# Residual top-2 mixture of experts with conditioned RMS-normed gating

A Trainium2 kernel in Tile, and a series of changes to it. Each change is traced through the code, then its result is given.

The kernel adds to `x` a top-2 mixture of eight three-layer experts over 4096 tokens, held as 128 partitions by 32 tokens. `first_part` and `second_part` compute gate scores, and part A (tokens `i` 0 to 7 of each partition) is routed first to fill eight expert tiles of 128 rows. The generator `rest()` routes part B, mostly on the Vector engine, in slices that `routing` and `finish` issue inside the early steps, while `table()` issues its one-hot matmuls at the head of those steps and in `finish`. Each `step` is a software pipeline: it gathers rows and gate weights by indirect DMA, runs `layer1`, `layer2` and `layer3` on successive tiles, and adds the result into `out` with an accumulating DMA. Tracked dependencies order reads and writes of tiles, explicit edges chain the accumulating DMAs, and a `tc.Switch` on `nextra` handles the variable number of last tiles.

## The reference

~~~python
import numpy as np
import jax
import jax.numpy as jnp
def _softmax(x, axis=-1):
    return jax.nn.softmax(x, axis=axis)
def _gelu(x):
    return jax.nn.gelu(x, approximate=True)
def _silu(x):
    return jax.nn.silu(x)
def _sigmoid(x):
    return jax.nn.sigmoid(x)
def _layernorm(x, axis=-1, eps=1e-05):
    m = jnp.mean(x, axis=axis, keepdims=True)
    v = jnp.var(x, axis=axis, keepdims=True)
    return (x - m) / jnp.sqrt(v + eps)
def _scatter_add(tgt, idx, src, axis=0):
    return tgt.at[idx].add(src)
def _segment_sum(src, seg, n):
    return jax.ops.segment_sum(src, seg, n)
kernel_name = 'mk_cond_resid_d1_seqx_r4_8c6c49'
def setup_inputs(seed: int=0):
    np.random.seed(seed)
    _w = jnp.asarray
    def _rec_inputs():
        import jax
        import jax.numpy as jnp
        _rk = jax.random.key(seed)
        x = -0.0002928 + 1 * jax.random.normal(jax.random.fold_in(_rk, 1), (64, 64, 256), jnp.float32)
        _lenS = 64 - jax.random.randint(jax.random.fold_in(_rk, 7), (64,), 0, max(1, 64 // 4) + 1, jnp.int32)
        _lenS2 = 64 - jax.random.randint(jax.random.fold_in(_rk, 8), (64,), 0, max(1, 64 // 4) + 1, jnp.int32)
        cond_256 = -0.106481 + 1.03144 * jax.random.normal(jax.random.fold_in(_rk, 11), (64, 64), jnp.float32)
        return (x, cond_256)
    x, cond_256 = _rec_inputs()
    def _L0_cond_setup():
        import jax, jax.numpy as jnp
        import numpy as np
        TOP_K = 2
        EPS = 1e-06
        B, S, H, G, E, M = (2, 512, 256, 64, 8, 512)
        key = jax.random.key(seed)
        ks = jax.random.split(key, 16)
        s_h = 1.0 / np.sqrt(H)
        s_g = 1.0 / np.sqrt(G)
        s_m = 1.0 / np.sqrt(M)
        return {'x': jax.random.normal(ks[0], (B, S, H), jnp.float32), 'genre_embed': jax.random.normal(ks[1], (B, 1, G), jnp.float32), 'rms_w': jnp.ones((H,), jnp.float32), 'wg_W': jax.random.normal(ks[2], (H, E), jnp.float32) * s_h, 'wg_b': jnp.zeros((E,), jnp.float32), 'gg_W': jax.random.normal(ks[3], (G, E), jnp.float32) * s_g, 'gg_b': jnp.zeros((E,), jnp.float32), 'W1': jax.random.normal(ks[4], (E, H, M), jnp.float32) * s_h, 'b1': jnp.zeros((E, M), jnp.float32), 'W2': jax.random.normal(ks[5], (E, M, M), jnp.float32) * s_m, 'b2': jnp.zeros((E, M), jnp.float32), 'W3': jax.random.normal(ks[6], (E, M, H), jnp.float32) * s_m, 'b3': jnp.zeros((E, H), jnp.float32)}
    _L0_cond_all = _L0_cond_setup()
    _L0_cond_in = {k: v for k, v in _L0_cond_all.items() if k in ('rms_w', 'wg_W', 'wg_b', 'gg_W', 'gg_b', 'W1', 'b1', 'W2', 'b2', 'W3', 'b3')}
    del _L0_cond_all
    return {'x': x, 'cond_256': cond_256, 'L0_cond_rms_w': _L0_cond_in['rms_w'], 'L0_cond_wg_W': _L0_cond_in['wg_W'], 'L0_cond_wg_b': _L0_cond_in['wg_b'], 'L0_cond_gg_W': _L0_cond_in['gg_W'], 'L0_cond_gg_b': _L0_cond_in['gg_b'], 'L0_cond_W1': _L0_cond_in['W1'], 'L0_cond_b1': _L0_cond_in['b1'], 'L0_cond_W2': _L0_cond_in['W2'], 'L0_cond_b2': _L0_cond_in['b2'], 'L0_cond_W3': _L0_cond_in['W3'], 'L0_cond_b3': _L0_cond_in['b3']}
def reference(x, cond_256, L0_cond_rms_w, L0_cond_wg_W, L0_cond_wg_b, L0_cond_gg_W, L0_cond_gg_b, L0_cond_W1, L0_cond_b1, L0_cond_W2, L0_cond_b2, L0_cond_W3, L0_cond_b3):
    import jax
    import jax.numpy as jnp
    def _L0_cond_ref(x, genre_embed, rms_w, wg_W, wg_b, gg_W, gg_b, W1, b1, W2, b2, W3, b3):
        import jax, jax.numpy as jnp
        import numpy as np
        TOP_K = 2
        EPS = 1e-06
        E = W1.shape[0]
        var = jnp.mean(x * x, axis=-1, keepdims=True)
        xn = rms_w * (x * jax.lax.rsqrt(var + EPS))
        gate = xn @ wg_W + wg_b + (genre_embed @ gg_W + gg_b)
        gate_w = jax.nn.softmax(gate, axis=-1)
        topk_w, topk_i = jax.lax.top_k(gate_w, TOP_K)
        cw = jnp.sum(jax.nn.one_hot(topk_i, E, dtype=x.dtype) * topk_w[..., None], axis=-2)
        h1 = jax.nn.relu(jnp.einsum('bsh,ehm->bsem', x, W1) + b1)
        h2 = jax.nn.relu(jnp.einsum('bsem,emn->bsen', h1, W2) + b2)
        out_e = jnp.einsum('bsen,enh->bseh', h2, W3) + b3
        return jnp.einsum('bseh,bse->bsh', out_e, cw)
    x = x + _L0_cond_ref(x, cond_256[:, None, :], L0_cond_rms_w, L0_cond_wg_W, L0_cond_wg_b, L0_cond_gg_W, L0_cond_gg_b, L0_cond_W1, L0_cond_b1, L0_cond_W2, L0_cond_b2, L0_cond_W3, L0_cond_b3)
    return x
_drawn_inputs = setup_inputs
def setup_inputs(seed=0):
    import zlib
    import numpy as np
    out = dict(_drawn_inputs(seed))
    spreads = {'L0_cond_rms_w': (1.0, 0.2),
     'L0_cond_wg_b': (0.0, 0.1),
     'L0_cond_gg_b': (0.0, 0.1),
     'L0_cond_b1': (0.0, 0.32),
     'L0_cond_b2': (0.0, 0.1),
     'L0_cond_b3': (0.0, 0.1)}
    factors = {}
    for name, (base, spread) in spreads.items():
        noise = np.random.default_rng([zlib.crc32(name.encode()), seed]).standard_normal(out[name].shape)
        drawn = base * np.exp(spread * noise) if base else spread * noise
        out[name] = jnp.asarray(drawn.astype(out[name].dtype))
    for name, factor in factors.items():
        out[name] = (out[name] * factor).astype(out[name].dtype)
    return out
~~~

## The kernel

This version passes the check below.

~~~python
from contextlib import ExitStack
import concourse.bass as bass
import concourse.tile as tile
from concourse import mybir
from concourse.bass import ts
from concourse.masks import make_identity
from concourse._compat import with_exitstack
F32 = mybir.dt.float32
F16 = mybir.dt.float16
I32 = mybir.dt.int32
AF = mybir.ActivationFunctionType
ALU = mybir.AluOpType
AX = mybir.AxisListType
EPS = 1e-6
BIG = 3.0e38
@with_exitstack
def kernel_body(
    ctx: ExitStack,
    tc: tile.TileContext,
    x: bass.AP,
    cond: bass.AP,
    rms_w: bass.AP,
    wg_W: bass.AP,
    wg_b: bass.AP,
    gg_W: bass.AP,
    gg_b: bass.AP,
    W1: bass.AP,
    b1: bass.AP,
    W2: bass.AP,
    b2: bass.AP,
    W3: bass.AP,
    b3: bass.AP,
    out: bass.AP,
):
    nc = tc.nc
    V = nc.vector
    P = 128
    B, S, H = x.shape
    G = cond.shape[1]
    E, _, M = W1.shape
    NT = B * S
    NI = NT // P
    TPB = 4
    NG = NI // TPB
    HC = H // P
    MC = M // P
    REP = P // B
    TOPK = 2
    NA = 8
    GA = NA // TPB
    NB = NI - NA
    BT = 128
    NPAIR = NT * TOPK
    NREST = (NPAIR - TOPK * BT + E * (BT - 1)) // BT
    NSURE = (NPAIR - E * BT) // BT
    GC = 16
    NCH = TOPK * NI // GC
    xrows = x.rearrange("b s h -> (b s) h")
    orows = out.rearrange("b s h -> (b s) h")
    xr = xrows.rearrange("(p i) h -> p i h", p=P)
    our = orows.rearrange("(p i) h -> p i h", p=P)
    cwdA = tc.dram_tile([NT, E], F32, name="cwdA")
    cwdR = tc.dram_tile([NT, E], F32, name="cwdR")
    const = ctx.enter_context(tc.tile_pool(name="const", bufs=1))
    wall = ctx.enter_context(tc.tile_pool(name="wall", bufs=1))
    psum = ctx.enter_context(tc.tile_pool(name="psum", bufs=1, space=bass.MemoryType.PSUM))
    PB = [psum.tile([P, 512], F32, tag=f"pb{k}", name=f"pb{k}") for k in range(8)]
    def buf(pool, shape, name, dt=F32):
        return pool.tile(shape, dt, tag=name, name=name)
    rings = {}
    def ring(pool, shape, tag, bufs, b, dt=F32):
        if tag not in rings:
            rings[tag] = [buf(pool, shape, f"{tag}_{k}", dt) for k in range(bufs)]
        return rings[tag][b % bufs]
    rwT = const.tile([P, HC], F32, name="rwT")
    nc.scalar.dma_start(rwT, rms_w.rearrange("(c p) -> p c", p=P))
    wg_in = const.tile([P, HC, E], F32, name="wg_in")
    nc.scalar.dma_start(wg_in, wg_W.rearrange("(c p) e -> p c e", p=P))
    cond_sb = const.tile([B, G], F32, name="cond_sb")
    nc.scalar.dma_start(cond_sb, cond)
    gg_sb = const.tile([G + 2, E], F32, name="gg_sb")
    nc.scalar.dma_start(gg_sb[0:G, :], gg_W)
    nc.scalar.dma_start(gg_sb[G : G + 1, :], gg_b.unsqueeze(0))
    nc.scalar.dma_start(gg_sb[G + 1 : G + 2, :], wg_b.unsqueeze(0))
    vecs = const.tile([2 * E * MC, P], F32, name="vecs")
    b3_sb = const.tile([P, E, H], F32, name="b3_sb")
    w1a = wall.tile([P, E, HC, M], F32, name="w1a")
    w2a = wall.tile([P, E, MC, M], F32, name="w2a")
    w3a = wall.tile([P, E, MC, H], F32, name="w3a")
    big = wall.tile([P, NG - GA, TPB, H], F32, name="big")
    bigf = big.rearrange("p j k h -> p (j k h)")
    hid = wall.tile([P, 4, MC, BT], F32, name="hid")
    ident = const.tile([P, P], F32, name="ident")
    make_identity(nc, ident)
    ones = const.tile([P, P], F32, name="ones")
    nc.gpsimd.memset(ones, 1.0)
    rank = const.tile([P, E], F32, name="rank")
    nc.gpsimd.iota(rank, [[-1, E]], base=E, channel_multiplier=0, allow_small_or_imprecise_dtypes=True)
    tri = const.tile([P, P], F32, name="tri")
    nc.gpsimd.affine_select(
        out=tri, in_=ones, pattern=[[1, P]], compare_op=ALU.is_gt, fill=0.0, base=0, channel_multiplier=-1
    )
    seg = const.tile([P, E, NB], F32, name="seg")
    nc.gpsimd.memset(seg, 1.0)
    nc.gpsimd.memset(seg[:, :, 0:1], 0.0)
    segA = const.tile([P, E, NA], F32, name="segA")
    nc.gpsimd.memset(segA, 1.0)
    nc.gpsimd.memset(segA[:, :, 0:1], 0.0)
    iotx = const.tile([P, P, GC], F16, name="iotx")
    nc.gpsimd.iota(iotx, [[1, P], [0, GC]], base=0, channel_multiplier=0, allow_small_or_imprecise_dtypes=True)
    iot = const.tile([P, NREST], F32, name="iot")
    nc.gpsimd.iota(iot, [[1, NREST]], base=0, channel_multiplier=0, allow_small_or_imprecise_dtypes=True)
    OFFA = NT // 2 - 4
    assert OFFA % NI >= NA
    toka = const.tile([P, NA], F32, name="toka")
    nc.gpsimd.iota(toka, [[1, NA]], base=-OFFA, channel_multiplier=NI, allow_small_or_imprecise_dtypes=True)
    tokc = const.tile([P, NI], F32, name="tokc")
    nc.gpsimd.iota(tokc, [[1, NI]], base=-NT // 2, channel_multiplier=NI, allow_small_or_imprecise_dtypes=True)
    tokv = const.tile([P, NI], F32, name="tokv")
    tok16 = const.tile([P, NI], F16, name="tok16")
    idxA = const.tile([P, E], I32, name="idxA")
    idxR = const.tile([P, NREST], I32, name="idxR")
    ebt = const.tile([P, NREST], I32, name="ebt")
    nex = const.tile([P, 1], I32, name="nex")
    vT = const.tile([P, 2, E, MC], F32, name="vT")
    xin = [big[:, j % (NG - GA)] for j in range(NG)]
    def load_x(j):
        nc.sync.dma_start(xin[j], xr[:, ts(j, TPB), :])
    gx = ctx.enter_context(tc.tile_pool(name="gx", bufs=1))
    def t2(name, n, dt=F32):
        return buf(gx, [P, n], name, dt)
    def t3(name, n):
        return buf(gx, [P, n, E], name)
    def te(name, dt=F32):
        return buf(gx, [P, E], name, dt)
    cw8B = t3("cw8B", NI)
    warm, ggate = te("warm"), te("ggate")
    wg_sb = buf(gx, [P, HC, 32], "wg_sb")
    condT = buf(gx, [G + 2, B, REP], "condT")
    ss = t2("ss", NI)
    graw = t3("graw", NI)
    gTs = buf(gx, [P, TPB * P], "gTs")
    ohA = buf(gx, [P, P, GC], "hotA", F16)
    sqs = {"A": buf(gx, [P, H], "sqA", F16), "V": buf(gx, [P, H], "sqV", F16)}
    TB = [PB[k] for k in (0, 1, 2, 5)]
    def squares(i, eng):
        xi = xin[i // TPB][:, i % TPB, :]
        if eng == "A":
            nc.scalar.activation(sqs[eng], xi, AF.Square, accum_out=ss[:, i : i + 1])
        else:
            V.tensor_tensor_reduce(sqs[eng], xi, xi, 1.0, 0.0, ALU.mult, ALU.add, ss[:, i : i + 1])
    def turn(j, c, n, eng):
        tp, xTc = TB[n], hid[:, n].rearrange("p c t -> p (c t)")
        for k in range(TPB):
            nc.tensor.transpose(tp[:, ts(k, P)], xin[j][:, k, ts(c, P)], ident)
        if eng == "V":
            V.tensor_copy(xTc, tp)
        else:
            nc.scalar.copy(xTc, tp)
    def gates(c, bufs, bank=PB[3]):
        for q, n in enumerate(bufs):
            nc.tensor.matmul(
                bank[32 * q : 32 * q + 32, :],
                lhsT=wg_sb[:, c, :],
                rhs=hid[:, n].rearrange("p c t -> p (c t)"),
                start=(c == 0),
                stop=(c == HC - 1),
            )
    def upright(nq, bank=PB[3], dst=PB[4]):
        R = 32 * nq
        nc.scalar.copy(gTs[0:R, :], bank[0:R, :])
        gtp = dst[:, 0 : TPB * R].rearrange("p (k r) -> p k r", k=TPB)
        for k in range(TPB):
            nc.tensor.transpose(gtp[:, k], gTs[0:R, ts(k, P)], ident[0:R, 0:R])
        return gtp.rearrange("p k (q e) -> p q k e", q=nq)[:, :, :, 0:E]
    class Part:
        def __init__(self, z, i0, i1):
            self.i0, self.i1, self.n, self.z = i0, i1, i1 - i0, z
            n = self.n
            self.t = {a: t2(f"{a}{z}", n) for a in ("var", "root", "y", "t", "rstd", "m1", "m2", "top", "den", "d2")}
            self.gate, self.w = t3(f"gate{z}", n), t3(f"w{z}", n)
            self.oh, self.pr = (buf(gx, [P, TOPK, n, E], f"{a}{z}") for a in ("oh", "pr"))
            self.inc = buf(gx, [P, E, n], f"inc{z}")
            self.seg = segA if z == "A" else seg
            self.off = PB[6][:, 448 : 448 + 2 * E].rearrange("p (a e) -> p a e", a=2)
            self.cw8 = cw8B[:, i0:i1, :] if z == "B" else t3("cw8A", n)
        def over_e(self, t):
            return t.unsqueeze(2).to_broadcast([P, self.n, E])
        def over_i(self, t):
            return t.unsqueeze(1).to_broadcast([P, self.n, E])
        def norm(self):
            var, root, y, t, rstd = (self.t[a] for a in ("var", "root", "y", "t", "rstd"))
            V.tensor_scalar(var, ss[:, self.i0 : self.i1], 1.0 / H, EPS, ALU.mult, ALU.add)
            nc.scalar.activation(root, var, AF.Sqrt)
            V.reciprocal(y, root)
            V.tensor_tensor(t, var, y, ALU.mult)
            V.tensor_tensor(t, t, y, ALU.mult)
            V.tensor_scalar(t, t, -0.5, 1.5, ALU.mult, ALU.add)
            V.tensor_tensor(rstd, y, t, ALU.mult)
        def choose(self, raw):
            m1, m2, top = (self.t[a] for a in ("m1", "m2", "top"))
            gate, left, rstd = self.gate, self.pr[:, 0], self.t["rstd"]
            if raw is None:
                V.tensor_tensor(gate, graw[:, self.i0 : self.i1, :], self.over_e(rstd), ALU.mult)
            else:
                q = raw.shape[1]
                V.tensor_tensor(
                    gate.rearrange("p (q k) e -> p q k e", q=q),
                    raw,
                    self.over_e(rstd).rearrange("p (q k) e -> p q k e", q=q),
                    ALU.mult,
                )
            yield
            V.tensor_tensor(gate, gate, self.over_i(ggate), ALU.add)
            yield
            for k, (g, m) in enumerate(((gate, m1), (left, m2))):
                sc = self.oh[:, k]
                V.tensor_reduce(m, g, AX.X, ALU.max)
                yield
                if k == 0:
                    nc.gpsimd.tensor_tensor(self.w, gate, self.over_e(m1), ALU.subtract)
                V.tensor_tensor(sc, g, self.over_e(m), ALU.is_equal)
                yield
                V.tensor_tensor(sc, sc, self.over_i(rank), ALU.mult)
                yield
                V.tensor_reduce(top, sc, AX.X, ALU.max)
                yield
                V.tensor_tensor(sc, sc, self.over_e(top), ALU.is_equal)
                yield
                if k == 0:
                    V.scalar_tensor_tensor(left, sc, -BIG, gate, ALU.mult, ALU.add)
                    yield
        def count(self):
            mask = self.pr[:, 1].rearrange("p i e -> p (i e)").rearrange("p (e i) -> p e i", e=E)
            V.tensor_tensor(mask.rearrange("p e i -> p i e"), self.oh[:, 0], self.oh[:, 1], ALU.add)
            V.tensor_tensor_scan(
                self.inc.rearrange("p e i -> p (e i)"),
                self.seg.rearrange("p e i -> p (e i)"),
                mask.rearrange("p e i -> p (e i)"),
                0.0,
                ALU.mult,
                ALU.add,
            )
        def totals(self):
            cnt = self.inc[:, :, self.n - 1]
            nc.tensor.matmul(self.off[:, 0, :], lhsT=tri, rhs=cnt, start=True, stop=True)
            nc.tensor.matmul(self.off[:, 1, :], lhsT=ones, rhs=cnt, start=True, stop=True)
        def pick(self, dst, vals):
            V.tensor_tensor(self.pr, vals.unsqueeze(1).to_broadcast([P, TOPK, self.n, E]), self.oh, ALU.mult)
            with nc.allow_low_precision(reason="one term of the sum is not 0, and ranks are exact"):
                V.tensor_reduce(dst, self.pr, AX.X, ALU.add)
        def exps(self):
            d2 = self.t["d2"]
            nc.scalar.activation(self.w, self.w, AF.Exp)
            V.tensor_tensor(d2, self.t["m2"], self.t["m1"], ALU.subtract)
            nc.scalar.activation(d2, d2, AF.Exp)
        def weights(self):
            den, d2 = self.t["den"], self.t["d2"]
            V.tensor_reduce(den, self.w, AX.X, ALU.add)
            V.reciprocal(den, den)
            V.tensor_tensor(d2, d2, den, ALU.mult)
        def spread(self, cwd, cw8, i0):
            nc.gpsimd.tensor_tensor(self.cw8, self.oh[:, 0], self.over_e(self.t["den"]), ALU.mult)
            nc.gpsimd.tensor_tensor(self.w, self.oh[:, 1], self.over_e(self.t["d2"]), ALU.mult)
            nc.gpsimd.tensor_tensor(self.cw8, self.cw8, self.w, ALU.add)
            nc.gpsimd.dma_start(cwd.rearrange("(p i) e -> p i e", p=P)[:, i0 : i0 + cw8.shape[1], :], cw8)
    pA, pB = Part("A", 0, NA), Part("B", NA, NI)
    lo16A = t2("lo16A", GC, F16)
    mvA = buf(gx, [P, GC, E], "mvA", F16)
    totA = te("totA")
    sa, sb = t2("sa", NREST), t2("sb", NREST)
    def load_weights(e):
        nc.sync.dma_start(w1a[:, e], W1[e].rearrange("(c p) m -> p c m", p=P))
        nc.sync.dma_start(w2a[:, e], W2[e].rearrange("(c p) n -> p c n", p=P))
        nc.sync.dma_start(w3a[:, e], W3[e].rearrange("(c p) h -> p c h", p=P))
    fills = []
    def first_part():
        nc.scalar.activation(warm, ones[:, 0:E], AF.Sqrt)
        V.memset(wg_sb, 0.0)
        V.memset(condT[G : G + 2, :, :], 1.0)
        nc.gpsimd.memset(cw8B, 0.0)
        nc.gpsimd.dma_start(cwdA.rearrange("(p i) e -> p i e", p=P)[:, NA:NI, :], cw8B[:, NA:NI, :])
        for j in range(NG - GA):
            nc.sync.dma_start(xin[j], xr[:, ts(j, TPB), :])
        nc.sync.dma_start(vecs[0 : E * MC, :], b1.rearrange("e (c p) -> (e c) p", p=P))
        nc.sync.dma_start(vecs[E * MC : 2 * E * MC, :], b2.rearrange("e (c p) -> (e c) p", p=P))
        cps = PB[6][0:G, 0:B]
        nc.tensor.transpose(cps, cond_sb, ident[:B, :B])
        for c in range(HC):
            V.tensor_scalar(wg_sb[:, c, 0:E], wg_in[:, c, :], rwT[:, c : c + 1], None, ALU.mult)
        for q in range(REP):
            V.tensor_copy(condT[0:G, :, q], cps)
        turn(0, 0, 0, "V")
        turn(0, 1, 1, "A")
        gps = PB[6][:, 64 : 64 + E]
        nc.tensor.matmul(gps, lhsT=condT.rearrange("g b r -> g (b r)"), rhs=gg_sb, start=True, stop=True)
        for i in range(TPB):
            squares(i, "VVAA"[i])
        turn(1, 0, 2, "V")
        turn(1, 1, 3, "A")
        for i in range(TPB):
            squares(TPB + i, "VVAA"[i])
        V.tensor_copy(ggate, gps)
        gates(0, (0, 2))
        gates(1, (1, 3))
        pA.norm()
        raw = upright(GA)
        for j in range(NG - GA, NG):
            nc.sync.dma_start(xin[j], xr[:, ts(j, TPB), :])
        load_weights(0)
        load_weights(1)
        fills.append(nc.sync.dma_start(our[:, 0:NA, :], xr[:, 0:NA, :]))
        load_weights(2)
        nc.sync.dma_start(b3_sb, b3.unsqueeze(0).to_broadcast([P, E, H]))
        for e in range(3, E):
            load_weights(e)
        fills.append(nc.sync.dma_start(our[:, NA:NI, :], xr[:, NA:NI, :]))
        for q in range(4):
            turn(GA + q, 0, q, "A")
        gates(0, range(4))
        squares(NA, "A")
        squares(NA + 1, "A")
        for _ in pA.choose(raw):
            pass
        pA.count()
        for q in range(2):
            turn(GA + q, 1, q, "A")
        pA.totals()
        slot = pA.gate
        V.scalar_tensor_tensor(
            slot, pA.inc.rearrange("p e i -> p i e"), -1.0, pA.over_i(pA.off[:, 0, :]), ALU.add, ALU.add
        )
        pA.pick(lo16A.rearrange("p (k i) -> p k i", k=TOPK), slot)
        V.tensor_tensor(ohA, iotx, lo16A.unsqueeze(1).to_broadcast([P, P, GC]), ALU.is_equal)
        V.tensor_tensor(
            mvA.rearrange("p (k i) e -> p k i e", k=TOPK),
            pA.oh,
            toka.unsqueeze(1).unsqueeze(3).to_broadcast([P, TOPK, NA, E]),
            ALU.mult,
        )
        V.tensor_copy(totA, pA.off[:, 1, :])
        for q in range(2, 4):
            turn(GA + q, 1, q, "A")
        squares(NA + 2, "A")
        gates(1, range(4))
        raw = upright(4)
        nc.scalar.copy(graw[:, NA : NA + 4 * TPB, :].rearrange("p (q k) e -> p q k e", q=4), raw)
        squares(NA + 3, "A")
        squares(NA + 4, "A")
        tabA = PB[7][:, 0:E]
        for g in range(GC):
            nc.tensor.matmul(tabA, lhsT=ohA[:, :, g], rhs=mvA[:, g, :], start=(g == 0), stop=(g == GC - 1))
        V.tensor_scalar(sa[:, 0:E], tabA, 0.0, float(NT), ALU.is_equal, ALU.mult)
        V.scalar_tensor_tensor(idxA, tabA, float(OFFA), sa[:, 0:E], ALU.add, ALU.add)
    def second_part():
        j0 = GA + 4
        for i in range(NA + 8, NI - 4):
            squares(i, "V")
        for c in range(HC):
            for q in range(2):
                turn(j0 + q, c, 2 * c + q, "A")
        for c in range(HC):
            gates(c, (2 * c, 2 * c + 1), PB[7])
        raw = upright(2, PB[7], PB[6])
        nc.scalar.copy(graw[:, j0 * TPB : NI, :].rearrange("p (q k) e -> p q k e", q=2), raw)
        vps = PB[6][:, 384 : 384 + 2 * E * MC]
        nc.tensor.transpose(vps, vecs, ident[: 2 * E * MC, : 2 * E * MC])
        V.tensor_copy(vT.rearrange("p l e c -> p (l e c)"), vps)
        for i in range(NA + 5, NA + 8):
            squares(i, "A")
    mms = []
    def table():
        for lo, hi, g in mms:
            nc.tensor.matmul(PB[7][:, 0:NREST], lhsT=lo, rhs=hi, start=(g == 0), stop=(g == TOPK * NI - 1))
        mms.clear()
    def rest():
        pB.norm()
        pA.exps()
        yield 1500
        pA.weights()
        pA.spread(cwdA, pA.cw8, 0)
        yield 600
        for _ in pB.choose(None):
            yield 420
        pB.count()
        yield 1100
        yield None
        pB.totals()
        more, mm, nbf, endb, base, offs = (te(a) for a in ("more", "mm", "nbf", "endb", "base", "offs"))
        nb_i = te("nb_i", I32)
        V.tensor_scalar(more, totA, float(-BT), 0.0, ALU.add, ALU.max)
        V.tensor_tensor(mm, more, pB.off[:, 1, :], ALU.add)
        V.tensor_scalar(nb_i, mm, float(BT - 1), None, ALU.add)
        V.tensor_scalar(nb_i, nb_i, BT.bit_length() - 1, None, ALU.arith_shift_right)
        V.tensor_copy(nbf, nb_i)
        V.tensor_tensor_scan(endb, ones[:, 0:E], nbf, 0.0, ALU.mult, ALU.add)
        V.tensor_scalar(nex, endb[:, E - 1 : E], float(-NSURE), None, ALU.add)
        V.tensor_tensor(base, endb, nbf, ALU.subtract)
        V.tensor_scalar(base, base, float(BT), None, ALU.mult)
        V.tensor_tensor(offs, base, more, ALU.add)
        V.scalar_tensor_tensor(offs, pB.off[:, 0, :], -1.0, offs, ALU.add, ALU.add)
        yield 2200
        slot = pB.gate
        V.tensor_tensor(slot, pB.inc.rearrange("p e i -> p i e"), pB.over_i(offs), ALU.add)
        yield 500
        sl, rk, low = (buf(gx, [P, TOPK, m], a) for a, m in (("sl", NI), ("rk", NA), ("low", NA)))
        pB.pick(sl[:, :, NA:NI], slot)
        yield 1200
        pA.pick(sl[:, :, 0:NA], pA.over_i(base))
        V.tensor_copy(rk, lo16A.rearrange("p (k i) -> p k i", k=TOPK))
        V.scalar_tensor_tensor(sl[:, :, 0:NA], rk, float(-BT), sl[:, :, 0:NA], ALU.add, ALU.add)
        V.tensor_scalar(low, rk, float(BT), float(-4 * NPAIR), ALU.is_lt, ALU.mult)
        V.tensor_tensor(sl[:, :, 0:NA], sl[:, :, 0:NA], low, ALU.add)
        yield 1200
        slf = sl.rearrange("p k i -> p (k i)")
        N2 = TOPK * NI
        sli, sub = t2("sli", N2, I32), t2("sub", N2, I32)
        lo16, hi16 = t2("lo16", N2, F16), t2("hi16", N2, F16)
        V.tensor_copy(sli, slf)
        V.tensor_scalar(sub, sli, P - 1, None, ALU.bitwise_and)
        V.tensor_copy(lo16, sub)
        V.tensor_scalar(sli, sli, P.bit_length() - 1, None, ALU.arith_shift_right)
        V.tensor_copy(hi16, sli)
        yield 1000
        pB.exps()
        yield 200
        pB.weights()
        yield 800
        nc.gpsimd.tensor_copy(cw8B[:, 0:NA, :], pA.cw8)
        pB.spread(cwdR, cw8B, 0)
        ebf = t2("ebf", NREST)
        ebc = gTs[:, 0 : NREST * (E - 1)].rearrange("p (t e) -> p t e", e=E - 1)
        V.tensor_tensor(
            ebc,
            iot.unsqueeze(2).to_broadcast([P, NREST, E - 1]),
            endb[:, 0 : E - 1].unsqueeze(1).to_broadcast([P, NREST, E - 1]),
            ALU.is_ge,
        )
        yield 750
        V.tensor_reduce(ebf, ebc, AX.X, ALU.add)
        V.tensor_copy(ebt, ebf)
        yield 950
        tab = PB[7][:, 0:NREST]
        LW, HW = P * GC // 2, NREST * GC // 2
        for c in range(NCH):
            cols = slice(c * GC, (c + 1) * GC)
            b0 = (c % 2) * (LW + 2 * HW)
            ohl = bigf[:, b0 : b0 + LW].bitcast(F16).rearrange("p (r g) -> p r g", g=GC)
            ohh = bigf[:, b0 + LW : b0 + LW + HW].bitcast(F16).rearrange("p (t g) -> p t g", g=GC)
            ohv = bigf[:, b0 + LW + HW : b0 + LW + 2 * HW].bitcast(F16).rearrange("p (g t) -> p g t", g=GC)
            V.tensor_tensor(ohl, iotx, lo16[:, cols].unsqueeze(1).to_broadcast([P, P, GC]), ALU.is_equal)
            yield 1250
            V.tensor_tensor(
                ohh, iotx[:, 0:NREST, :], hi16[:, cols].unsqueeze(1).to_broadcast([P, NREST, GC]), ALU.is_equal
            )
            yield 750
            i0 = c * GC % NI
            V.tensor_tensor(
                ohv.rearrange("p g t -> p t g"),
                ohh,
                tok16[:, i0 : i0 + GC].unsqueeze(1).to_broadcast([P, NREST, GC]),
                ALU.mult,
            )
            for g in range(GC):
                mms.append((ohl[:, :, g], ohv[:, g, :], c * GC + g))
            yield 1300
        yield None
        V.tensor_scalar(sa, tab, 0.0, -1.0, ALU.is_gt, ALU.mult)
        V.scalar_tensor_tensor(sa, tab, float(NT // 2), sa, ALU.add, ALU.add)
        V.tensor_scalar(sb, tab, 0.0, float(NT), ALU.is_equal, ALU.mult)
        V.tensor_tensor(idxR, sa, sb, ALU.add)
        yield 800
    run = ctx.enter_context(tc.tile_pool(name="run", bufs=1))
    ww, xT, h1s, h2s, ex, cgs = {}, {}, {}, {}, {}, {}
    adds = []
    def index(b):
        return idxA[:, b : b + 1] if b < E else idxR[:, b - E : b - E + 1]
    def fetch(dst, src, b):
        nc.gpsimd.indirect_dma_start(
            out=dst,
            out_offset=None,
            in_=src,
            in_offset=bass.IndirectOffsetOnAxis(ap=index(b), axis=0),
            bounds_check=NT - 1,
            oob_is_err=False,
        )
    def gather(b):
        g = ring(run, [P, H], "xg", 3, b)
        fetch(g, xrows, b)
    def gather_cw(b):
        cg = cgs[b] = ring(run, [P, E], "cg", 3, b)
        fetch(cg, (cwdA if b < E else cwdR)[:, :], b)
    def transpose_x(b):
        g = rings["xg"][b % 3]
        tp = PB[4][:, 0 : HC * BT].rearrange("p (c t) -> p c t", c=HC)
        for c in range(HC):
            nc.tensor.transpose(tp[:, c, :], g[:, ts(c, P)], ident)
        xTb = ring(run, [P, HC, BT], "xTb", 2, b)
        V.tensor_copy(xTb, tp)
        xT[b] = xTb
    st1 = bigf[:, 0 : HC * M].rearrange("p (c m) -> p c m", c=HC)
    st3 = bigf[:, HC * M : HC * M + MC * H].rearrange("p (c h) -> p c h", c=MC)
    st2 = bigf[:, HC * M + MC * H :].rearrange("p (s c m) -> p s c m", s=2, c=MC)
    def stage_1(b):
        if b < E:
            ww[b] = [w1a[:, b], vT[:, :, b, :], w2a[:, b], w3a[:, b]]
            return
        loads, (e,) = nc.values_load_multi_w_load_instructions(
            ebt[0:1, b - E : b - E + 1],
            engines=[mybir.EngineType.DVE],
            min_val=0,
            max_val=E - 1,
            skip_runtime_bounds_check_because="a count of E - 1 comparisons",
        )
        for ld in loads:
            tc.keep_in_program_order(ld)
        e = ex[b] = bass.ds(e, 1)
        w1 = st1
        bb = ring(run, [P, 2, MC], "bb", 3, b)
        V.tensor_copy(w1, w1a[:, e].rearrange("p e c m -> p (e c) m"))
        V.tensor_copy(bb.unsqueeze(2), vT[:, :, e])
        ww[b] = [w1, bb, None, None]
    def stage_2(b):
        if b < E:
            return
        w2 = st2[:, b % 2]
        V.tensor_copy(w2, w2a[:, ex[b]].rearrange("p e c m -> p (e c) m"))
        ww[b][2] = w2
    def stage_3(b):
        cg = cgs.pop(b)
        bc = ring(run, [P, H], "bc", 2, b)
        if b < E:
            cw, b3e = cg[:, b : b + 1], b3_sb[:, b, :]
        else:
            e = ex.pop(b)
            w3 = st3
            V.tensor_copy(w3, w3a[:, e].rearrange("p e c m -> p (e c) m"))
            ww[b][3] = w3
            cw = ring(run, [P, 1], "cw", 3, b)
            V.tensor_copy(cw, cg[:, e])
            b3e = b3_sb[:, e].rearrange("p e h -> p (e h)")
        V.tensor_scalar(bc, b3e, cw, None, ALU.mult)
        ww[b] += [cw, bc]
    def layer1(b):
        w1, bb = ww[b][0:2]
        xTb = xT.pop(b)
        h1 = hid[:, b % 2]
        for m in range(MC):
            ph = PB[m][:, 0:BT]
            for c in range(HC):
                nc.tensor.matmul(
                    ph, lhsT=w1[:, c, ts(m, P)], rhs=xTb[:, c, :], start=(c == 0), stop=(c == HC - 1)
                )
            nc.scalar.activation(h1[:, m, :], ph, AF.Relu, bias=bb[:, 0, m : m + 1])
        h1s[b] = h1
    def layer2(b):
        _, bb, w2 = ww[b][0:3]
        h1 = h1s.pop(b)
        h2 = hid[:, 2 + b % 2]
        for n in range(MC):
            ph = PB[n][:, 0:BT]
            for m in range(MC):
                nc.tensor.matmul(
                    ph, lhsT=w2[:, m, ts(n, P)], rhs=h1[:, m, :], start=(m == 0), stop=(m == MC - 1)
                )
            nc.scalar.activation(h2[:, n, :], ph, AF.Relu, bias=bb[:, 1, n : n + 1])
        h2s[b] = h2
    def layer3(b):
        w3, cw, bc = ww.pop(b)[3:6]
        h2 = h2s.pop(b)
        y = ring(run, [P, H], "y", 2, b)
        po = PB[5][:, 0:H]
        for n in range(MC):
            nc.tensor.matmul(po, lhsT=h2[:, n, :], rhs=w3[:, n, :], start=(n == 0), stop=(n == MC - 1))
        V.scalar_tensor_tensor(y, po, cw, bc, ALU.mult, ALU.add)
        add = nc.gpsimd.indirect_dma_start(
            out=orows,
            out_offset=bass.IndirectOffsetOnAxis(ap=index(b), axis=0),
            in_=y,
            in_offset=None,
            bounds_check=NT - 1,
            oob_is_err=False,
            compute_op=ALU.add,
        )
        if b < E:
            tc.declare_no_dep(add.ins, fills[1].ins, reason="the first E tiles hold tokens of the first part alone")
        behind = [adds[-1]] if adds else [fills[0]]
        if b == E:
            behind.append(fills[1])
        for a in behind:
            tc.add_manual_dep(
                add.ins,
                a.ins.name,
                mybir.DependencyInfo(mybir.DependencyClass.Sync, mybir.DependencyReason.DATA),
                reason="a token's row is read and written back",
            )
        adds.append(add)
    def step(s, last, more=None):
        late = s + 2 == E
        if s + 2 < last and not late:
            gather(s + 2)
        if s == 1:
            gather_cw(0)
        if s < last:
            layer1(s)
        if s + 1 < last:
            transpose_x(s + 1)
            stage_1(s + 1)
        if s == last:
            layer3(s - 2)
            stage_3(s - 1)
        if 1 <= s <= last:
            layer2(s - 1)
        if more is not None:
            more()
        if s + 1 < last:
            stage_2(s + 1)
        if s >= 2 and s != last:
            layer3(s - 2)
        if 1 <= s < last:
            stage_3(s - 1)
        if late:
            gather(s + 2)
        if 1 <= s < last:
            gather_cw(s)
    SURE = E + NSURE
    CUT = SURE - 2
    for k in range(3):
        nc.gpsimd.memset(ring(run, [P, H], "xg", 3, k), 0.0)
        nc.gpsimd.memset(ring(run, [P, E], "cg", 3, k), 0.0)
    V.tensor_scalar(tokv, tokc, 0.0, None, ALU.is_ge)
    V.tensor_tensor(tokv, tokv, tokc, ALU.add)
    V.tensor_copy(tok16, tokv)
    with tc.manual_schedule():
        first_part()
        gather(0)
        gather(1)
        second_part()
        stage_1(0)
        transpose_x(0)
        for i in range(NI - 4, NI):
            squares(i, "V")
        other = rest()
        def routing(ns):
            while ns > 0:
                c = next(other, None)
                if c is None:
                    break
                ns -= c
        def finish():
            for c in other:
                if c is None:
                    table()
        routing(1)
        for s in range(E - 1):
            table()
            step(s, SURE, more=lambda: routing(4600) if s < E - 2 else finish())
    ENGS = (mybir.EngineType.PE, mybir.EngineType.DVE, mybir.EngineType.Activation, mybir.EngineType.Pool)
    for s in range(E - 1, CUT):
        if s == CUT - 2:
            loads, (nextra,) = nc.values_load_multi_w_load_instructions(
                nex[0:1, 0:1],
                min_val=0,
                max_val=NREST - NSURE,
                skip_runtime_bounds_check_because="the tiles behind the first E are NSURE to NREST",
            )
            for ld in loads:
                tc.keep_in_program_order(ld)
        if s == CUT - 1:
            tc.switch_hint({e: nextra for e in ENGS}, NREST - NSURE + 1, "tail")
        step(s, SURE)
    kept = (ww, xT, h1s, h2s, ex, cgs)
    state = [{k: list(v) if isinstance(v, list) else v for k, v in d.items()} for d in kept]
    done = list(adds)
    for k in tc.Switch(nextra, NREST - NSURE + 1, hint="tail"):
        for d, old in zip(kept, state):
            d.clear()
            d.update({b: list(v) if isinstance(v, list) else v for b, v in old.items()})
        adds[:] = done
        for s in range(CUT, SURE + k + 2):
            step(s, SURE + k)
_INS = [
    "x", "cond_256", "L0_cond_rms_w", "L0_cond_wg_W", "L0_cond_wg_b", "L0_cond_gg_W", "L0_cond_gg_b",
    "L0_cond_W1", "L0_cond_b1", "L0_cond_W2", "L0_cond_b2", "L0_cond_W3", "L0_cond_b3",
]
_OUTS = [((64, 64, 256), "float32")]
def kernel(**inputs):
    import numpy as _np
    import concourse.bacc as _bacc
    import concourse.tile as _tile
    from concourse import mybir as _mybir
    from concourse.bass_utils import run_bass_kernel_spmd as _run
    nc = _bacc.Bacc("TRN2", target_bir_lowering=False, num_devices=1)
    arrays, args = {}, []
    for name in _INS:
        a = _np.ascontiguousarray(inputs[name])
        arrays[f"in_{name}_dram"] = a
        args.append(nc.dram_tensor(f"in_{name}_dram", a.shape, _mybir.dt.from_np(a.dtype), kind="ExternalInput").ap())
    for i, (shape, dtype) in enumerate(_OUTS):
        dt = _mybir.dt.from_np(_np.dtype(dtype))
        args.append(nc.dram_tensor(f"out_{i}_dram", shape, dt, kind="ExternalOutput").ap())
    with _tile.TileContext(nc) as tc:
        kernel_body(tc, *args)
    r = _run(nc, [arrays], core_ids=[0])
    got = tuple(r.results[0][f"out_{i}_dram"] for i in range(len(_OUTS)))
    return got[0]
~~~

## The check

Each version is built for the chip and then run in the instruction-level simulator with its race detector on. The run must end, and the outputs must be finite and agree with the reference within bounds. A version can fail by a data race (a PSUM bank conflict among them), a semaphore race, a deadlock, NaN or inf, wrong values, a read of memory that it has not written, or a refusal by the build. The simulator fills memory that was never written with NaN and refuses most reads of bytes that still belong to an earlier tile. Tile gives a tile its slot at its first write; tiles of one tag take their slots in the order in which the code first writes them, while other ready work may be reordered; a deadlock over slots is found when the kernel is built.

## Change 1, to the kernel above

~~~diff
--- before.py
+++ after.py
@@ -599,8 +599,6 @@
         late = s + 2 == E
         if s + 2 < last and not late:
             gather(s + 2)
-        if s == 1:
-            gather_cw(0)
         if s < last:
             layer1(s)
         if s + 1 < last:
@@ -621,7 +619,7 @@
             stage_3(s - 1)
         if late:
             gather(s + 2)
-        if 1 <= s < last:
+        if s < last:
             gather_cw(s)
     SURE = E + NSURE
     CUT = SURE - 2
~~~

The change drops the separate `gather_cw(0)` at the head of `step(1)` and lets the closing `gather_cw(s)` of `step` run from `s` equal to 0. Two things are to be checked: whether `pA.spread` has been issued to `cwdA` before `gather_cw(0)` reads it in `step(0)`, and whether each `cg` buffer of the ring is free of its earlier reader when `gather_cw` refills it.

`routing(1)` runs `rest()` up to `yield 1500`, which issues `pB.norm()` and `pA.exps()` and spends the budget. In `step(0)` the call `more()` is `routing(4600)`, and its first slice issues `pA.weights()` and `pA.spread(cwdA, pA.cw8, 0)` before `yield 600`. The line `gather_cw(s)` with `s` equal to 0 closes the same `step(0)`. Rows `i` 0 to 7 of `cwdA` are therefore written earlier in the code, rows 8 to 31 were filled with zeros in `first_part`, and the tracked read-after-write makes the gather wait for both.

`ring(run, [P, E], "cg", 3, b)` hands tile `b` buffer `b % 3`. For `b < E` the scalar `cw` is a view of that buffer, last read by `layer3(b)` in `step(b + 2)`. For later tiles `stage_3(b)` copies the column out in `step(b + 1)`. The refill is `gather_cw(b + 3)` at the end of `step(b + 3)`. Buffer 0 is filled in step 0, last read in step 2 and refilled in step 3, so each buffer is free when it is refilled.

Verdict: it passes the check.

Result: the version passed the check.

## Change 2, on top of change 1

~~~diff
--- before.py
+++ after.py
@@ -157,10 +157,10 @@
             V.tensor_copy(xTc, tp)
         else:
             nc.scalar.copy(xTc, tp)
-    def gates(c, bufs, bank=PB[3]):
+    def gates(c, bufs):
         for q, n in enumerate(bufs):
             nc.tensor.matmul(
-                bank[32 * q : 32 * q + 32, :],
+                PB[3][32 * q : 32 * q + 32, :],
                 lhsT=wg_sb[:, c, :],
                 rhs=hid[:, n].rearrange("p c t -> p (c t)"),
                 start=(c == 0),
@@ -318,8 +318,6 @@
         for q in range(4):
             turn(GA + q, 0, q, "A")
         gates(0, range(4))
-        squares(NA, "A")
-        squares(NA + 1, "A")
         for _ in pA.choose(raw):
             pass
         pA.count()
@@ -341,12 +339,9 @@
         V.tensor_copy(totA, pA.off[:, 1, :])
         for q in range(2, 4):
             turn(GA + q, 1, q, "A")
-        squares(NA + 2, "A")
         gates(1, range(4))
         raw = upright(4)
         nc.scalar.copy(graw[:, NA : NA + 4 * TPB, :].rearrange("p (q k) e -> p q k e", q=4), raw)
-        squares(NA + 3, "A")
-        squares(NA + 4, "A")
         tabA = PB[7][:, 0:E]
         for g in range(GC):
             nc.tensor.matmul(tabA, lhsT=ohA[:, :, g], rhs=mvA[:, g, :], start=(g == 0), stop=(g == GC - 1))
@@ -354,20 +349,19 @@
         V.scalar_tensor_tensor(idxA, tabA, float(OFFA), sa[:, 0:E], ALU.add, ALU.add)
     def second_part():
         j0 = GA + 4
-        for i in range(NA + 8, NI - 4):
-            squares(i, "V")
         for c in range(HC):
             for q in range(2):
                 turn(j0 + q, c, 2 * c + q, "A")
         for c in range(HC):
-            gates(c, (2 * c, 2 * c + 1), PB[7])
-        raw = upright(2, PB[7], PB[6])
+            gates(c, (2 * c, 2 * c + 1))
+        raw = upright(2)
         nc.scalar.copy(graw[:, j0 * TPB : NI, :].rearrange("p (q k) e -> p q k e", q=2), raw)
-        vps = PB[6][:, 384 : 384 + 2 * E * MC]
+        vps = PB[6][:, 256 : 256 + 2 * E * MC]
         nc.tensor.transpose(vps, vecs, ident[: 2 * E * MC, : 2 * E * MC])
+        pA.exps()
         V.tensor_copy(vT.rearrange("p l e c -> p (l e c)"), vps)
-        for i in range(NA + 5, NA + 8):
-            squares(i, "A")
+        pA.weights()
+        pA.spread(cwdA, pA.cw8, 0)
     mms = []
     def table():
         for lo, hi, g in mms:
@@ -375,11 +369,7 @@
         mms.clear()
     def rest():
         pB.norm()
-        pA.exps()
         yield 1500
-        pA.weights()
-        pA.spread(cwdA, pA.cw8, 0)
-        yield 600
         for _ in pB.choose(None):
             yield 420
         pB.count()
@@ -600,6 +590,7 @@
         if s + 2 < last and not late:
             gather(s + 2)
         if s < last:
+            gather_cw(s)
             layer1(s)
         if s + 1 < last:
             transpose_x(s + 1)
@@ -619,7 +610,7 @@
             stage_3(s - 1)
         if late:
             gather(s + 2)
-        if s < last:
+        if 1 <= s < last:
             gather_cw(s)
     SURE = E + NSURE
     CUT = SURE - 2
@@ -649,21 +640,18 @@
             for c in other:
                 if c is None:
                     table()
-        routing(1)
+        routing(2000)
         for s in range(E - 1):
             table()
             step(s, SURE, more=lambda: routing(4600) if s < E - 2 else finish())
     ENGS = (mybir.EngineType.PE, mybir.EngineType.DVE, mybir.EngineType.Activation, mybir.EngineType.Pool)
+    nextra = nc.values_load(
+        nex[0:1, 0:1],
+        min_val=0,
+        max_val=NREST - NSURE,
+        skip_runtime_bounds_check_because="the tiles behind the first E are NSURE to NREST",
+    )
     for s in range(E - 1, CUT):
-        if s == CUT - 2:
-            loads, (nextra,) = nc.values_load_multi_w_load_instructions(
-                nex[0:1, 0:1],
-                min_val=0,
-                max_val=NREST - NSURE,
-                skip_runtime_bounds_check_because="the tiles behind the first E are NSURE to NREST",
-            )
-            for ld in loads:
-                tc.keep_in_program_order(ld)
         if s == CUT - 1:
             tc.switch_hint({e: nextra for e in ENGS}, NREST - NSURE + 1, "tail")
         step(s, SURE)
~~~

The change removes several `squares` calls, routes the second part's gates through `PB[3]` and `PB[4]`, moves part A's weights into `second_part`, adds an early `gather_cw(s)` and loads `nextra` earlier. Two things are to be checked: whether repeated `gather_cw(s)` calls leave `cg` right for `stage_3`, and whether every column of `ss` that `pB.norm` reads has been written.

`step(s)` now gathers into `cg` buffer `s % 3` ahead of `layer1(s)`, and again at its end for `s` of 1 or more. Both calls take the same index column and the same source, so the second rewrites equal values. The earlier holder, tile `s - 3`, was last read by `layer3(s - 3)` in `step(s - 1)` at the latest, and `stage_3(s)` runs in `step(s + 1)`. `pA.spread(cwdA, pA.cw8, 0)` stands in `second_part`, ahead of `gather_cw(0)`. This place holds.

`ss` has 32 columns, and `squares(i, eng)` writes column `i`. `first_part` still calls it for 0 to 7. The calls for 8 to 12 in `first_part`, and those for 13 to 15 and 16 to 27 in `second_part`, are deleted. What remains is `for i in range(NI - 4, NI):`, which writes 28 to 31.

`routing(2000)` starts `rest()` with `pB.norm()`, whose first instruction reads `ss[:, self.i0 : self.i1]`, columns 8 to 31. Of these 24 columns only 4 are written and 20, columns 8 to 27, never are. The read of `ss` meets bytes that no instruction wrote, and `rstd` would be made from them.

Verdict: it reads memory that it has not written, or goes out of bounds.

Result: the version read memory that it had not written, or went out of bounds.

~~~text
RuntimeError: Attempt to read data for sbuf tensor ss_133 (id: 39) accessed memory that's partially uninitialized
~~~

## Change 3, on top of change 1

This one passes the check and is taken as given; some later changes start from it.

~~~diff
--- before.py
+++ after.py
@@ -157,19 +157,19 @@
             V.tensor_copy(xTc, tp)
         else:
             nc.scalar.copy(xTc, tp)
-    def gates(c, bufs, bank=PB[3]):
+    def gates(c, bufs):
         for q, n in enumerate(bufs):
             nc.tensor.matmul(
-                bank[32 * q : 32 * q + 32, :],
+                PB[3][32 * q : 32 * q + 32, :],
                 lhsT=wg_sb[:, c, :],
                 rhs=hid[:, n].rearrange("p c t -> p (c t)"),
                 start=(c == 0),
                 stop=(c == HC - 1),
             )
-    def upright(nq, bank=PB[3], dst=PB[4]):
+    def upright(nq):
         R = 32 * nq
-        nc.scalar.copy(gTs[0:R, :], bank[0:R, :])
-        gtp = dst[:, 0 : TPB * R].rearrange("p (k r) -> p k r", k=TPB)
+        nc.scalar.copy(gTs[0:R, :], PB[3][0:R, :])
+        gtp = PB[4][:, 0 : TPB * R].rearrange("p (k r) -> p k r", k=TPB)
         for k in range(TPB):
             nc.tensor.transpose(gtp[:, k], gTs[0:R, ts(k, P)], ident[0:R, 0:R])
         return gtp.rearrange("p k (q e) -> p q k e", q=nq)[:, :, :, 0:E]
@@ -182,7 +182,7 @@
             self.oh, self.pr = (buf(gx, [P, TOPK, n, E], f"{a}{z}") for a in ("oh", "pr"))
             self.inc = buf(gx, [P, E, n], f"inc{z}")
             self.seg = segA if z == "A" else seg
-            self.off = PB[6][:, 448 : 448 + 2 * E].rearrange("p (a e) -> p a e", a=2)
+            self.off = PB[6][:, 128 : 128 + 2 * E].rearrange("p (a e) -> p a e", a=2)
             self.cw8 = cw8B[:, i0:i1, :] if z == "B" else t3("cw8A", n)
         def over_e(self, t):
             return t.unsqueeze(2).to_broadcast([P, self.n, E])
@@ -318,8 +318,6 @@
         for q in range(4):
             turn(GA + q, 0, q, "A")
         gates(0, range(4))
-        squares(NA, "A")
-        squares(NA + 1, "A")
         for _ in pA.choose(raw):
             pass
         pA.count()
@@ -341,12 +339,9 @@
         V.tensor_copy(totA, pA.off[:, 1, :])
         for q in range(2, 4):
             turn(GA + q, 1, q, "A")
-        squares(NA + 2, "A")
         gates(1, range(4))
         raw = upright(4)
         nc.scalar.copy(graw[:, NA : NA + 4 * TPB, :].rearrange("p (q k) e -> p q k e", q=4), raw)
-        squares(NA + 3, "A")
-        squares(NA + 4, "A")
         tabA = PB[7][:, 0:E]
         for g in range(GC):
             nc.tensor.matmul(tabA, lhsT=ohA[:, :, g], rhs=mvA[:, g, :], start=(g == 0), stop=(g == GC - 1))
@@ -354,20 +349,19 @@
         V.scalar_tensor_tensor(idxA, tabA, float(OFFA), sa[:, 0:E], ALU.add, ALU.add)
     def second_part():
         j0 = GA + 4
-        for i in range(NA + 8, NI - 4):
-            squares(i, "V")
         for c in range(HC):
             for q in range(2):
                 turn(j0 + q, c, 2 * c + q, "A")
         for c in range(HC):
-            gates(c, (2 * c, 2 * c + 1), PB[7])
-        raw = upright(2, PB[7], PB[6])
+            gates(c, (2 * c, 2 * c + 1))
+        raw = upright(2)
         nc.scalar.copy(graw[:, j0 * TPB : NI, :].rearrange("p (q k) e -> p q k e", q=2), raw)
-        vps = PB[6][:, 384 : 384 + 2 * E * MC]
+        vps = PB[6][:, 256 : 256 + 2 * E * MC]
         nc.tensor.transpose(vps, vecs, ident[: 2 * E * MC, : 2 * E * MC])
+        pA.exps()
         V.tensor_copy(vT.rearrange("p l e c -> p (l e c)"), vps)
-        for i in range(NA + 5, NA + 8):
-            squares(i, "A")
+        pA.weights()
+        pA.spread(cwdA, pA.cw8, 0)
     mms = []
     def table():
         for lo, hi, g in mms:
@@ -375,11 +369,7 @@
         mms.clear()
     def rest():
         pB.norm()
-        pA.exps()
         yield 1500
-        pA.weights()
-        pA.spread(cwdA, pA.cw8, 0)
-        yield 600
         for _ in pB.choose(None):
             yield 420
         pB.count()
@@ -600,6 +590,7 @@
         if s + 2 < last and not late:
             gather(s + 2)
         if s < last:
+            gather_cw(s)
             layer1(s)
         if s + 1 < last:
             transpose_x(s + 1)
@@ -619,8 +610,6 @@
             stage_3(s - 1)
         if late:
             gather(s + 2)
-        if s < last:
-            gather_cw(s)
     SURE = E + NSURE
     CUT = SURE - 2
     for k in range(3):
@@ -636,8 +625,8 @@
         second_part()
         stage_1(0)
         transpose_x(0)
-        for i in range(NI - 4, NI):
-            squares(i, "V")
+        for i in range(NA, NI):
+            squares(i, "AV"[i % 2])
         other = rest()
         def routing(ns):
             while ns > 0:
@@ -649,21 +638,18 @@
             for c in other:
                 if c is None:
                     table()
-        routing(1)
+        routing(2000)
         for s in range(E - 1):
             table()
             step(s, SURE, more=lambda: routing(4600) if s < E - 2 else finish())
     ENGS = (mybir.EngineType.PE, mybir.EngineType.DVE, mybir.EngineType.Activation, mybir.EngineType.Pool)
+    nextra = nc.values_load(
+        nex[0:1, 0:1],
+        min_val=0,
+        max_val=NREST - NSURE,
+        skip_runtime_bounds_check_because="the tiles behind the first E are NSURE to NREST",
+    )
     for s in range(E - 1, CUT):
-        if s == CUT - 2:
-            loads, (nextra,) = nc.values_load_multi_w_load_instructions(
-                nex[0:1, 0:1],
-                min_val=0,
-                max_val=NREST - NSURE,
-                skip_runtime_bounds_check_because="the tiles behind the first E are NSURE to NREST",
-            )
-            for ld in loads:
-                tc.keep_in_program_order(ld)
         if s == CUT - 1:
             tc.switch_hint({e: nextra for e in ENGS}, NREST - NSURE + 1, "tail")
         step(s, SURE)
~~~

## Change 4, to the kernel above

~~~diff
--- before.py
+++ after.py
@@ -651,21 +651,18 @@
             for c in other:
                 if c is None:
                     table()
-        routing(1)
+        routing(2000)
         for s in range(E - 1):
             table()
             step(s, SURE, more=lambda: routing(4600) if s < E - 2 else finish())
     ENGS = (mybir.EngineType.PE, mybir.EngineType.DVE, mybir.EngineType.Activation, mybir.EngineType.Pool)
+    nextra = nc.values_load(
+        nex[0:1, 0:1],
+        min_val=0,
+        max_val=NREST - NSURE,
+        skip_runtime_bounds_check_because="the tiles behind the first E are NSURE to NREST",
+    )
     for s in range(E - 1, CUT):
-        if s == CUT - 2:
-            loads, (nextra,) = nc.values_load_multi_w_load_instructions(
-                nex[0:1, 0:1],
-                min_val=0,
-                max_val=NREST - NSURE,
-                skip_runtime_bounds_check_because="the tiles behind the first E are NSURE to NREST",
-            )
-            for ld in loads:
-                tc.keep_in_program_order(ld)
         if s == CUT - 1:
             tc.switch_hint({e: nextra for e in ENGS}, NREST - NSURE + 1, "tail")
         step(s, SURE)
~~~

The change raises the opening routing budget from 1 to 2000 and loads `nextra` through `nc.values_load` before the loop up to `CUT`. Two things are to be checked: whether `nextra` is read after `nex` is written and holds until `tc.Switch`, and whether the shifted yields of `rest()` keep each `ohl` and `ohv` half of `bigf` intact until `table()` has issued its matmuls.

`nex` is a `const` tile with one writer, `V.tensor_scalar(nex, endb[:, E - 1 : E], float(-NSURE), None, ALU.add)` in `rest()`. `finish()` drains `rest()` in `step(6)`, inside the `with tc.manual_schedule():` block, and `nc.values_load` stands after that block, so the tracked read of `nex` follows the write. No later line writes `nex` or assigns `nextra` again before `tc.switch_hint` in step 61 and `tc.Switch`.

`routing(2000)` takes the yields 1500 and 600. `step(0)` then takes 11 yields of 420, and `step(1)` takes the last 2, then 1100, and breaks at `yield None`. `step(2)` takes 2200, 500, 1200 and 1200. `step(3)` takes 1000, 200, 800, 750, 950 and 1250, ending on chunk 0's `ohl`.

`step(4)` finishes chunk 0 and all of chunk 1. `table()` at the head of `step(5)` issues both chunks' 32 matmuls before chunk 2 overwrites half 0 and chunk 3's `ohl` and `ohh` overwrite half 1. `table()` in `step(6)` issues chunk 2, and `finish()` completes chunk 3 and issues it at the last `yield None`.

Verdict: it passes the check.

Result: the version passed the check.

## Change 5, on top of change 3

~~~diff
--- before.py
+++ after.py
@@ -638,18 +638,21 @@
             for c in other:
                 if c is None:
                     table()
-        routing(2000)
+        routing(1)
         for s in range(E - 1):
             table()
             step(s, SURE, more=lambda: routing(4600) if s < E - 2 else finish())
     ENGS = (mybir.EngineType.PE, mybir.EngineType.DVE, mybir.EngineType.Activation, mybir.EngineType.Pool)
-    nextra = nc.values_load(
-        nex[0:1, 0:1],
-        min_val=0,
-        max_val=NREST - NSURE,
-        skip_runtime_bounds_check_because="the tiles behind the first E are NSURE to NREST",
-    )
     for s in range(E - 1, CUT):
+        if s == CUT - 2:
+            loads, (nextra,) = nc.values_load_multi_w_load_instructions(
+                nex[0:1, 0:1],
+                min_val=0,
+                max_val=NREST - NSURE,
+                skip_runtime_bounds_check_because="the tiles behind the first E are NSURE to NREST",
+            )
+            for ld in loads:
+                tc.keep_in_program_order(ld)
         if s == CUT - 1:
             tc.switch_hint({e: nextra for e in ENGS}, NREST - NSURE + 1, "tail")
         step(s, SURE)
~~~

The change lowers the opening routing budget from 2000 to 1 and moves the `nextra` load into the loop at `CUT - 2`, held in program order. Two things are to be checked: whether the later pace of `rest()` lets `table()` read each half of `bigf` before a later chunk overwrites it, and whether `nextra` is loaded on every engine before `tc.switch_hint` and `tc.Switch` use it.

`routing(1)` stops at `yield 1500`. `step(0)` takes 11 yields of 420 from `pB.choose(None)`, `step(1)` takes the other 2 and 1100, then breaks at `yield None`. `step(2)` takes 2200, 500, 1200 and 1200. `step(3)` takes 1000, 200, 800, 750, 950 and 1250, so it ends with chunk 0's `ohl`. `step(4)` completes chunks 0 and 1, one in each half of `bigf`. The `table()` that opens `step(5)` issues their 32 matmuls before chunk 2 writes half 0 and chunk 3 starts on half 1. `table()` in `step(6)` issues chunk 2; `finish()` completes chunk 3 and issues it at `yield None`. No half is rewritten ahead of its matmuls.

`CUT` is 62, so the Python loop `range(E - 1, CUT)` covers 7 to 61 and always meets `s == CUT - 2`, which is 60. `nex` was written during `step(2)`. The load passes no `engines=`, unlike the `engines=[mybir.EngineType.DVE]` in `stage_1`, so it is not narrowed to one engine. Each load stands in the code ahead of `tc.switch_hint` in step 61 and of `tc.Switch`, which use `nextra`.

Verdict: it passes the check.

Result: the version passed the check.

## Change 6, on top of change 3

~~~diff
--- before.py
+++ after.py
@@ -140,7 +140,7 @@
     ss = t2("ss", NI)
     graw = t3("graw", NI)
     gTs = buf(gx, [P, TPB * P], "gTs")
-    ohA = buf(gx, [P, P, GC], "hotA", F16)
+    ohA = buf(gx, [P, P, GC], "ohA", F16)
     sqs = {"A": buf(gx, [P, H], "sqA", F16), "V": buf(gx, [P, H], "sqV", F16)}
     TB = [PB[k] for k in (0, 1, 2, 5)]
     def squares(i, eng):
@@ -182,7 +182,7 @@
             self.oh, self.pr = (buf(gx, [P, TOPK, n, E], f"{a}{z}") for a in ("oh", "pr"))
             self.inc = buf(gx, [P, E, n], f"inc{z}")
             self.seg = segA if z == "A" else seg
-            self.off = PB[6][:, 128 : 128 + 2 * E].rearrange("p (a e) -> p a e", a=2)
+            self.off = PB[6][:, 448 : 448 + 2 * E].rearrange("p (a e) -> p a e", a=2)
             self.cw8 = cw8B[:, i0:i1, :] if z == "B" else t3("cw8A", n)
         def over_e(self, t):
             return t.unsqueeze(2).to_broadcast([P, self.n, E])
@@ -318,6 +318,8 @@
         for q in range(4):
             turn(GA + q, 0, q, "A")
         gates(0, range(4))
+        squares(NA, "A")
+        squares(NA + 1, "A")
         for _ in pA.choose(raw):
             pass
         pA.count()
~~~

The change renames the one-hot buffer's tag from `hotA` to `ohA`, moves `off` to column 448 of `PB[6]`, and adds `squares(NA, "A")` and `squares(NA + 1, "A")` to `first_part`. Two things are to be checked: whether `off` stays disjoint from `gps` and `vps` in `PB[6]`, and whether no two tiles that `buf` makes in `gx` need one tag's single slot at once.

`PB[6]` holds `gps` in columns 64 to 71, `vps` in 256 to 319 and `off` now in 448 to 463 of 512, so the three stay disjoint. The added `squares` calls write `ss` columns 8 and 9 from `xin[2]`, and the later loop over `range(NA, NI)` writes the same sums again.

`buf` uses its name as the tag, and `gx` has `bufs=1`. `Part("A", 0, NA)` names `self.oh` by `f"{a}{z}"`, which is also `ohA`. Two different tiles now share one slot.

`pA.choose(raw)` writes `self.oh` first and takes that slot. The tile is released only behind its last reader, `pA.pick(sl[:, :, 0:NA], pA.over_i(base))` in `rest()`. Between them stands `V.tensor_tensor(ohA, iotx, ...)`, the first write of the one-hot tile: one slot, one held, none free. The pick is Vector work written after it, and `with tc.manual_schedule():` keeps the written order. The one-hot write waits for the release, the release waits for the pick, and the pick waits behind the one-hot write, so the build cannot proceed.

Verdict: it deadlocks.

Result: the version deadlocked.

~~~text
DeadlockException: Deadlock detected!
Tile ohA_136 (needed by I-345, InstTensorTensor from kernel.py::334) is waiting for a slot of tag 'ohA' (without tag= or offset=, a tile's tag is its name) of pool 'gx' (bufs=1); all of that tag's slots are held by ohA_151.
If the tiles on a line above must be live at the same time, raise bufs= for their tag or give some of them another tag.
  line 688, in kernel: with _tile.TileContext(nc) as tc:
~~~
